# A change to a kernel

A Trainium2 kernel in Tile. Each change is traced through the code before it is run; then its result is given, and at the end why.

## The inputs

From the reference program:

~~~python
kernel_name = 'mk_sandwich_d1_jaxref_r4_36db59'
~~~

The reference program's inputs, by name, type and shape:

~~~text
L0_attn_x: float32 [8, 512, 512]
L0_attn_W_dkv: float32 [512, 128]
L0_attn_b_dkv: float32 [128]
L0_attn_W_dq: float32 [512, 128]
L0_attn_b_dq: float32 [128]
L0_attn_W_uk: float32 [128, 0]
L0_attn_b_uk: float32 [0]
L0_attn_W_uv: float32 [128, 512]
L0_attn_b_uv: float32 [512]
L0_attn_W_uq: float32 [128, 0]
L0_attn_b_uq: float32 [0]
L0_attn_W_qr: float32 [128, 512]
L0_attn_b_qr: float32 [512]
L0_attn_W_kr: float32 [512, 512]
L0_attn_b_kr: float32 [512]
L0_attn_W_o: float32 [512, 512]
L0_attn_b_o: float32 [512]
L0_ffn_SU_ug: float32 [512]
L0_ffn_SU_dp: float32 [2048]
L0_ffn_Wscale_ug: float32 [4096]
L0_ffn_Wscale_dp: float32 [512]
L0_ffn_W_up: float32 [2048, 512]
L0_ffn_W_gate: float32 [2048, 512]
L0_ffn_W_down: float32 [512, 2048]
~~~

## The kernel

This version passes the check below. Parts that the changes do not touch are left out, as marked.

~~~python
import math
from contextlib import ExitStack
import concourse.bass as bass
import concourse.tile as tile
from concourse import mybir
from concourse.bass import ds, ts
from concourse.masks import make_identity
from concourse._compat import with_exitstack
F32 = mybir.dt.float32
BF16 = mybir.dt.bfloat16
I32 = mybir.dt.int32
AF = mybir.ActivationFunctionType
ALU = mybir.AluOpType
AX = mybir.AxisListType
P = 128
NB, S, D = 8, 512, 512
DH, GH = 32, 4
NK = D // P
NT = S // P
INTER = 2048
NI = INTER // P
EPS = 1e-5
QSCALE = 1.0 / math.sqrt(DH)
C_BDKV, C_BDQ, C_BKR, C_BQR = 0, 1, 2, 6
C_SU, C_SUDP, C_WSU, C_WSG, C_BUV, C_END = 10, 14, 30, 46, 62, 66
# ... lines 26 to 45 left out
):
    nc = tc.nc
    PSUM = bass.MemoryType.PSUM
    const = ctx.enter_context(tc.tile_pool(name="const", bufs=1))
    stat = ctx.enter_context(tc.tile_pool(name="stat", bufs=12))
    dram = ctx.enter_context(tc.tile_pool(name="x1", bufs=1, space=bass.MemoryType.DRAM))
    x1d = [dram.tile([S, D], F32, name=f"x1d{b}", tag=f"x1d{b}") for b in range(NB)]
    ident = const.tile([P, P], F32, name="ident")
    make_identity(nc, ident)
    nhalf = const.tile([P, NT], F32, name="nhalf")
    nc.vector.memset(nhalf, -0.5)
    pv = const.tile([P, C_END], F32, name="pv")
    nc.gpsimd.dma_start(out=pv, in_=pvec)
    h128 = const.tile([P, P], F32, name="h128")
    wsdp_bc = const.tile([P, D], F32, name="wsdp_bc")
    su = const.tile([P, NK, 1], F32, name="su")
    wsu = const.tile([P, NI], F32, name="wsu")
    bqs = const.tile([P, NK], F32, name="bqs")
    def scales():
        nc.vector.tensor_scalar_mul(bqs, pv[:, C_BQR : C_BQR + NK], QSCALE)
        nc.vector.tensor_scalar_mul(su[:, :, 0], pv[:, C_SU : C_SU + NK], 1.0 / math.sqrt(D))
        nc.vector.tensor_mul(wsu, pv[:, C_WSU : C_WSU + NI], pv[:, C_SUDP : C_SUDP + NI])
        nc.vector.tensor_scalar_mul(wsu, wsu, 1.0 / math.sqrt(INTER))
    eps = const.tile([P, NT], F32, name="eps")
    nc.vector.memset(eps, EPS)
    zero = const.tile([P, NT], F32, name="zero")
    nc.vector.memset(zero, 0.0)
    qkv = ctx.enter_context(tc.tile_pool(name="a_qkv", bufs=2))
    xpool = ctx.enter_context(tc.tile_pool(name="a_x", bufs=1))
    xt_p = ctx.enter_context(tc.tile_pool(name="a_xt", bufs=2))
    def bn(dst, src, name):
        st = stat.tile([P, 6], F32, tag="st", name=f"st_{name}")
        nc.vector.bn_stats(out=st, in_=src)
        nc.vector.bn_aggr(out=dst, in_=st)
    def inverse_std(mv, n, name):
        rs = stat.tile([P, NT], F32, tag="rs", name=f"rs_{name}")
        nc.vector.tensor_add(rs[:, :n], mv[:, :n, 1], eps[:, :n])
        nc.gpsimd.tensor_tensor(rs[:, :n], rs[:, :n], nhalf[:, :n], ALU.pow)
        return rs
    def shift_of(mv, rs, n, name):
        sh = stat.tile([P, NT], F32, tag="sh", name=f"sh_{name}")
        nc.vector.tensor_mul(sh[:, :n], mv[:, :n, 0], rs[:, :n])
        nc.vector.tensor_sub(sh[:, :n], zero[:, :n], sh[:, :n])
        return sh
    NP = NB // 2
    NH = NI // 2
# ... lines 92 to 95 left out
    wdd = dram.tile([P, NI * D], F32, name="wdd", tag="wdd")
    def load_unit(p, i, what):
        u = units.index((p, i, what))
        pool, tag = (xpool, "x") if u % 3 == 0 else (xt_p, "xT")
        t = pool.tile([P, NT, D], F32, tag=tag, name=f"w_{p}_{i}_{what}")
        w = t.rearrange("p t d -> p (t d)").rearrange("p (s k m) -> p s k m", k=2, m=P)
        wt[p, i, what] = w
        if p > 0:
            nc.sync.dma_start(
                out=w[:, 0:7].rearrange("p s k m -> p (s k m)"), in_=wsd[i, what]
            )
            return
        for h in range(2):
            nc.sync.dma_start(
                out=w[:, 2 * h : 2 * h + 2].rearrange("p s k m -> p (s k) m"),
                in_=wsrc[what][:, ts(i + h * NH, P)].rearrange("(k p) m -> p k m", p=P),
            )
    def combine(i, what):
        w = wt[0, i, what]
        nc.gpsimd.tensor_add(w[:, S1], w[:, S3], w[:, A22])
        nc.gpsimd.tensor_sub(w[:, S3], w[:, A11], w[:, S3])
        nc.gpsimd.tensor_sub(w[:, S2], w[:, S1], w[:, A11])
        nc.gpsimd.tensor_sub(w[:, S4], w[:, A12], w[:, S2])
    def keep_unit(i, what):
        wsd[i, what] = dram.tile([P, 7 * 2 * P], F32, name=f"wsd_{i}_{what}", tag=f"wsd{i}{what}")
        nc.sync.dma_start(
            out=wsd[i, what], in_=wt[0, i, what][:, 0:7].rearrange("p s k m -> p (s k m)")
        )
    rows = [(b, t) for b in range(NB) for t in range(NT)]
    room = {}
    xrow, xflat, xb = {}, {}, {}
    def in_load(j):
        b, t = rows[j]
        xrow[j] = room["xin"](f"xin_{b}_{t}")
        nc.sync.dma_start(out=xrow[j], in_=x1d[b][ts(t, P), :])
    def in_stats(j):
        mv = stat.tile([P, NT, 2], F32, tag="mvf", name=f"mvf_{j}")
        bn(mv[:, 0, :], xrow[j], f"f{j}")
        xrow[j] = xrow[j], mv, inverse_std(mv, 1, f"f{j}")
    def in_norm(j):
        xr_, mv, rs = xrow[j]
        sh = shift_of(mv, rs, 1, f"f{j}")
        nc.scalar.activation(xr_, xr_, AF.Identity, bias=sh[:, 0:1], scale=rs[:, 0:1])
        xrow[j] = xr_
    def in_flip(j):
        ps = room["bank"](f"fxt_{j}").rearrange("p (k q) -> p k q", k=NK)
        for k in range(NK):
            nc.tensor.transpose(ps[:, k, :], xrow[j][:, ts(k, P)], ident)
        xflat[j] = room["flat"](f"xflat_{j}")
        nc.vector.tensor_mul(xflat[j], ps, su.to_broadcast([P, NK, P]))
    def in_had(j):
        b, t = rows[j]
        if t == 0:
            xb[b] = qkv.tile([P, NK, S], F32, tag=("kT", "qT")[b % 2], name=f"xb_{b}")
        ps = room["bank"](f"fxh_{j}").rearrange("p (k q) -> p k q", k=NK)
        nc.tensor.matmul(ps, lhsT=h128, rhs=xflat[j], start=True, stop=True)
        z, a = room["z"](f"xz_{j}"), room["a"](f"xa_{j}")
        nc.scalar.copy(z, ps)
        zv = z.rearrange("p (a t) q -> p a t q", t=2)
        av = a.rearrange("p (a t) q -> p a t q", t=2)
        nc.gpsimd.tensor_add(av[:, :, 0, :], zv[:, :, 0, :], zv[:, :, 1, :])
        nc.gpsimd.tensor_sub(av[:, :, 1, :], zv[:, :, 0, :], zv[:, :, 1, :])
        d = xb[b][:, :, ts(t, P)]
        nc.gpsimd.tensor_add(d[:, 0:2, :], a[:, 0:2, :], a[:, 2:4, :])
        nc.gpsimd.tensor_sub(d[:, 2:4, :], a[:, 0:2, :], a[:, 2:4, :])
    ops = {}
    def operand(p, k):
        b11, b21 = xb[2 * p][:, 0:2], xb[2 * p][:, 2:4]
        b12, b22 = xb[2 * p + 1][:, 0:2], xb[2 * p + 1][:, 2:4]
        if k == 0:
            ops[p] = {"B11": b11, "B21": b21, "B22": b22}
        o = ops[p]
        if k % 2 == 0:
            o["home"] = qkv.tile([P, NT, D], F32, tag="v", name=f"T{k + 1}_{p}")
        o[f"T{k + 1}"] = o["home"][:, 2 * (k % 2) : 2 * (k % 2) + 2]
        a, b = [(b12, b11), (b22, o.get("T1")), (b22, b12), (b21, o.get("T2"))][k]
        nc.vector.tensor_sub(o[f"T{k + 1}"], a, b)
    with ExitStack() as actx:
        wa = actx.enter_context(tc.tile_pool(name="wa", bufs=1))
        row = actx.enter_context(tc.tile_pool(name="a_row", bufs=4))
        cproj = actx.enter_context(tc.tile_pool(name="a_c", bufs=1))
        rp = actx.enter_context(tc.tile_pool(name="a_rope", bufs=3))
        pp = actx.enter_context(tc.tile_pool(name="a_p", bufs=1))
        fo = actx.enter_context(tc.tile_pool(name="a_fold", bufs=1))
        op = actx.enter_context(tc.tile_pool(name="a_o", bufs=2))
        sm = actx.enter_context(tc.tile_pool(name="a_sm", bufs=2))
        ps_s = actx.enter_context(tc.tile_pool(name="ps_s", bufs=3, space=PSUM))
        ps_o = actx.enter_context(tc.tile_pool(name="ps_o", bufs=1, space=PSUM))
        ps_f = actx.enter_context(tc.tile_pool(name="ps_f", bufs=1, space=PSUM))
        rdram = actx.enter_context(
            tc.tile_pool(name="rd", bufs=2, space=bass.MemoryType.DRAM)
# ... lines 187 to 189 left out
        def load_x(b, by=1):
            xs[b] = xpool.tile([P, NT, D], F32, tag="x", name=f"x{b}")
            xv = x[b].rearrange("(c p) d -> p c d", p=P)
            for c in range(0, NT, by):
                nc.sync.dma_start(out=xs[b][:, c : c + by, :], in_=xv[:, c : c + by, :])
        def load_row(b, t):
            xr[b, t] = row.tile([P, D], F32, tag="xr", name=f"xr_{b}_{t}", bufs=2)
            nc.sync.dma_start(out=xr[b, t], in_=x[b, ts(t, P), :])
        load_x(0)
        wdkv_sb = wa.tile([P, NK, P], F32, name="wdkv_sb")
        wdq_sb = wa.tile([P, NK, P], F32, name="wdq_sb")
        wkr_sb = wa.tile([P, NK, D], F32, name="wkr_sb")
        wuv_sb = wa.tile([P, D], F32, name="wuv_sb")
        wqr_sb = wa.tile([P, D], F32, name="wqr_sb")
        wo_sb = wa.tile([P, NK, D], F32, name="wo_sb")
        cs = wa.tile([P, 2, S], F32, name="cs")
# ... lines 206 to 211 left out
        nc.sync.dma_start(out=wo_sb, in_=wo.rearrange("(k p) m -> p k m", p=P))
        nc.sync.dma_start(out=h128, in_=had)
        nc.sync.dma_start(out=wsdp_bc, in_=ws_dp.partition_broadcast(P))
        ident_b = wa.tile([P, P], BF16, name="ident_b")
        ones_b = wa.tile([P, P], BF16, name="ones_b")
        ones_f = wa.tile([P, DH], F32, name="ones_f")
        bo3 = wa.tile([P, D], BF16, name="bo3")
        parts = []
        for i in range(2):
            parts.append(wa.tile([P, NT, GH, DH], BF16, name=f"parts{i}"))
# ... lines 222 to 224 left out
        def bank(wide, name):
            if wide or end:
                return ps_s.tile([P, 2, S], F32, tag="s", name=name)[:, 0, :]
            return ps_f.tile([P, S], F32, tag="f", name=name)
        made = []
        def out_bias_in():
            lin = rp.tile([P, S], F32, tag="lin", name="bo_in")
            nc.sync.dma_start(out=lin, in_=b_o.partition_broadcast(P))
            rep = rp.tile([P, S], F32, tag="rot", name="buv_rep", bufs=2)
            repv = rep.rearrange("p (k q) -> p k q", k=NK)
            for k in range(NK):
                nc.vector.tensor_scalar(
                    repv[:, k, :], ident, 0.0, pv[:, C_BUV + k : C_BUV + k + 1], ALU.mult, ALU.add
                )
            made.append((lin, repv))
        def out_bias():
            lin, repv = made.pop()
            ps = bank(False, "ps_bo")
            for k in range(NK):
                nc.tensor.matmul(
                    ps, lhsT=repv[:, k, :], rhs=wo_sb[:, k, :], start=(k == 0), stop=(k == NK - 1)
                )
            nc.vector.tensor_add(lin, ps, lin)
            hi = rp.tile([P, S], F32, tag="rot", name="bo_hi", bufs=2)
            def upper_row():
                nc.vector.tensor_single_scalar(
                    hi.bitcast(I32), lin.bitcast(I32), -65536, op=ALU.bitwise_and
                )
            upper_row()
            nc.vector.tensor_scalar_mul(bo3, hi, ident[:, 0:1])
            nc.vector.tensor_sub(lin, lin, hi)
            upper_row()
            nc.vector.scalar_tensor_tensor(bo3, hi, ident[:, 1:2], bo3, ALU.mult, ALU.add)
            nc.vector.tensor_sub(lin, lin, hi)
            nc.vector.scalar_tensor_tensor(bo3, lin, ident[:, 2:3], bo3, ALU.mult, ALU.add)
        stats = {}
        def x_stats(b, t):
            if t == 0:
                stats[b] = stat.tile([P, NT, 2], F32, tag="mvx", name=f"mvx_{b}")
            bn(stats[b][:, t, :], xs[b][:, t, :], f"x{b}_{t}")
            if t == NT - 1:
                stats[b] = stats[b], inverse_std(stats[b], NT, f"x{b}")
        def x_shift(b):
            mv, rs = stats[b]
            stats[b] = rs, shift_of(mv, rs, NT, f"x{b}")
        def x_norm(b, t):
            rs, sh = stats[b]
            xn[b, t] = row.tile([P, D], F32, tag="xn", name=f"xn_{b}_{t}", bufs=3)
            nc.scalar.activation(
                xn[b, t], xs[b][:, t, :], AF.Identity, bias=sh[:, t : t + 1], scale=rs[:, t : t + 1]
            )
        def x_flip(b, t, wide=False):
            if t == 0:
                xT[b] = xt_p.tile([P, NK, S], F32, tag="xT", name=f"xT_{b}")
            ps = bank(wide, f"xt_{b}_{t}").rearrange("p (k q) -> p k q", k=NK)
            for k in range(NK):
                nc.tensor.transpose(ps[:, k, :], xn[b, t][:, ts(k, P)], ident)
            def leave():
                nc.scalar.copy(xT[b][:, :, ts(t, P)], ps)
            if wide:
                return leave
            leave()
        def compress(b, what, wide=False):
            w, col = {"ckv": (wdkv_sb, C_BDKV), "cq": (wdq_sb, C_BDQ)}[what]
            ps = bank(wide, f"ps_{what}_{b}")
            for k in range(NK):
                nc.tensor.matmul(
                    ps, lhsT=w[:, k, :], rhs=xT[b][:, k, :], start=(k == 0), stop=(k == NK - 1)
                )
            c = cproj.tile([P, S], F32, tag=what, name=f"{what}_{b}")
            nc.scalar.activation(c, ps, AF.Identity, bias=pv[:, col : col + 1])
            cT[b, what] = c
        def rotate(dst, ps, bias, scale, name, second=None):
            lin = rp.tile([P, S], F32, tag="lin", name=f"lin_{name}")
            nc.scalar.activation(lin, ps, AF.Identity, bias=bias, scale=scale)
            def rest():
                rot = rp.tile([P, S], F32, tag="rot", name=f"rot_{name}", bufs=2)
                nc.vector.stream_shuffle(rot, lin, swap)
                nc.gpsimd.tensor_mul(lin, lin, cs[:, 0, :])
                (second or nc.gpsimd).tensor_mul(rot, rot, cs[:, 1, :])
                nc.gpsimd.tensor_add(dst, lin, rot)
            turns.append(rest)
        turns = []
        def turn():
            while turns:
                turns.pop(0)()
        def key(b, g, wide=False):
            if g == 0:
                kT[b] = qkv.tile([P, NK, S], F32, tag="kT", name=f"kT_{b}")
            ps = bank(wide, f"ps_k_{b}_{g}")
            for k in range(NK):
                nc.tensor.matmul(
                    ps,
                    lhsT=wkr_sb[:, k, ts(g, P)],
                    rhs=xT[b][:, k, :],
                    start=(k == 0),
                    stop=(k == NK - 1),
                )
            rotate(
                kT[b][:, g, :], ps, pv[:, C_BKR + g : C_BKR + g + 1], 1.0, f"k{b}_{g}",
                nc.vector if wide else None,
            )
        def query(b, g, wide=False):
            if g == 0:
                qT[b] = qkv.tile([P, NK, S], F32, tag="qT", name=f"qT_{b}")
            ps = bank(wide, f"ps_q_{b}_{g}")
            nc.tensor.matmul(
                ps, lhsT=wqr_sb[:, ts(g, P)], rhs=cT[b, "cq"], start=True, stop=True
            )
            rotate(
                qT[b][:, g, :], ps, bqs[:, g : g + 1], QSCALE, f"q{b}_{g}",
                nc.vector if wide else None,
            )
        def value(b, t, wide=False):
            if t == 0:
                vv[b] = qkv.tile([P, NT, D], F32, tag="v", name=f"v_{b}")
            ps = bank(wide, f"ps_v_{b}_{t}")
            nc.tensor.matmul(
                ps, lhsT=cT[b, "ckv"][:, ts(t, P)], rhs=wuv_sb, start=True, stop=True
            )
            nc.scalar.copy(vv[b][:, t, :], ps)
        NF = D // 16
        folds = []
        def fold_load(n):
            w = fo.tile([P, NI, NF], F32, tag="w", name=f"fw_{n}")
            nc.sync.dma_start(
                out=w, in_=w_downT[:, ts(n, NF)].rearrange("(c p) m -> p c m", p=P)
            )
            folds.append((n, w))
        def fold(n):
            _, w = folds.pop(0)
            ps = bank(False, f"fd_{n}").rearrange("p (c m) -> p c m", c=NI)
            nc.tensor.matmul(ps, lhsT=h128, rhs=w, start=True, stop=True)
            z = fo.tile([P, NI, NF], F32, tag="z", name=f"fz_{n}")
            a = fo.tile([P, NI, NF], F32, tag="a", name=f"fa_{n}")
            nc.scalar.copy(z, ps)
            def level(src, dst, h):
                sv = src.rearrange("p (a t b) n -> p a t (b n)", t=2, b=h)
                dv = dst.rearrange("p (a t b) n -> p a t (b n)", t=2, b=h)
                nc.vector.tensor_add(dv[:, :, 0, :], sv[:, :, 0, :], sv[:, :, 1, :])
                nc.vector.tensor_sub(dv[:, :, 1, :], sv[:, :, 0, :], sv[:, :, 1, :])
            def keep():
                nc.sync.dma_start(
                    out=wdd.rearrange("p (c m) -> p c m", c=NI)[:, :, ts(n, NF)], in_=w
                )
            levels.extend(
                [
                    lambda: level(z, a, 1),
                    lambda: level(a, z, 2),
                    lambda: level(z, a, 4),
                    lambda: level(a, w, 8),
                    keep,
                ]
            )
        levels = []
        brow, nms, pt, o_ps, o_sb, rec = {}, {}, {}, {}, {}, {}
        NG = NB * NK
        def row_max(n, qc):
            b, g = divmod(n, NK)
            if qc == 0:
                nms[n] = sm.tile([P, NT, GH], F32, tag="nm", name=f"nm_{n}")
            sp = [
                ps_s.tile([P, 2, S], F32, tag="s", name=f"s_{n}_{qc}_{h}") for h in range(2)
            ]
            for j in range(GH):
                rows = slice(j * DH, (j + 1) * DH)
                nc.tensor.matmul(
                    sp[j // 2][:, j % 2, :],
                    lhsT=qT[b][rows, g, ts(qc, P)],
                    rhs=kT[b][rows, g, :],
                    start=True,
                    stop=True,
                )
            for h in range(2):
                nc.vector.tensor_reduce(
                    nms[n][:, qc, 2 * h : 2 * h + 2], sp[h], AX.X, ALU.max, negate=True
                )
        def split(n):
            m, rest = parts[n % 2], nms[n]
            for i in range(2):
                nc.gpsimd.tensor_copy(m[:, :, :, i], rest)
                nc.gpsimd.tensor_sub(rest, rest, m[:, :, :, i])
            nc.gpsimd.tensor_copy(m[:, :, :, 2], rest)
        def bias_rows(n):
            ps = ps_f.tile([P, NT, P], BF16, tag="f", name=f"ps_b_{n}")
            for qc in range(NT):
                nc.tensor.transpose(
                    ps[:, qc, :], parts[n % 2][:, qc].rearrange("p j r -> p (j r)"), ident_b
                )
            brow[n] = sm.tile([P, NT, P], BF16, tag="brow", name=f"brow_{n}")
            nc.scalar.copy(brow[n], ps)
        def scores_t(n, c):
            b, g = divmod(n, NK)
            sp = [
                ps_s.tile([P, 2, S], F32, tag="s", name=f"t_{n}_{c}_{h}") for h in range(2)
            ]
            for j in range(GH):
                rows = slice(j * DH, (j + 1) * DH)
                nc.tensor.matmul(
                    sp[j // 2][:, j % 2, :],
                    lhsT=ones_b[rows, :],
                    rhs=brow[n][rows].rearrange("p t q -> p (t q)"),
                    start=True,
                    stop=False,
                )
            for j in range(GH):
                rows = slice(j * DH, (j + 1) * DH)
                nc.tensor.matmul(
                    sp[j // 2][:, j % 2, :],
                    lhsT=kT[b][rows, g, ts(c, P)],
                    rhs=qT[b][rows, g, :],
                    start=False,
                    stop=True,
                )
            for h in range(2):
                pt[n, c, h] = pp.tile(
                    [P, 2, S], F32, tag=f"p{c % 2}{h}", name=f"p_{n}_{c}_{h}", bufs=3 - c % 2
                )
                nc.scalar.activation(pt[n, c, h], sp[h], AF.Exp)
        def add_up(n, c):
            for j in range(GH):
                into = pt[n, c - 1, j // 2][:, j % 2, :]
                nc.gpsimd.tensor_add(into, into, pt[n, c, j // 2][:, j % 2, :])
        def weigh(n, c):
            b, g = divmod(n, NK)
            if c == 0:
                o_ps[n] = ps_o.tile([P, S], F32, tag="o", name=f"ops_{n}")
            for j in range(GH):
                nc.tensor.matmul(
                    o_ps[n][j * DH : (j + 1) * DH, :],
                    lhsT=vv[b][:, c, ds(g * P + j * DH, DH)],
                    rhs=pt[n, c, j // 2][:, j % 2, :],
                    start=(c == 0),
                    stop=(c == NT - 1),
                )
            if c == NT - 1:
                o_sb[n] = op.tile([P, S], F32, tag="osb", name=f"osb_{n}")
                nc.scalar.copy(o_sb[n], o_ps[n])
        def sums(n):
            ps = ps_f.tile([P, S], F32, tag="f", name=f"l_{n}")
            for c in (0, 2):
                for j in range(GH):
                    nc.tensor.matmul(
                        ps[j * DH : (j + 1) * DH, :],
                        lhsT=ones_f,
                        rhs=pt[n, c, j // 2][:, j % 2, :],
                        start=c == 0,
                        stop=c == 2,
                    )
            rec[n] = op.tile([P, S], F32, tag="rec", name=f"rec_{n}")
            if n == NG - 1:
                nc.vector.reciprocal(rec[n], ps)
                return
            nc.scalar.copy(rec[n], ps)
            lc[n] = sm.tile([P, S // DH], F32, tag="lc", name=f"lc_{n}")
            for j in range(GH):
                rows = slice(j * DH, (j + 1) * DH)
                nc.sync.dma_start(out=lc[n][rows, :], in_=rec[n][j * DH : j * DH + 1, :])
        def invert(n):
            rc = sm.tile([P, S // DH], F32, tag="rc", name=f"rc_{n}")
            nc.vector.reciprocal(rc, lc[n])
            rd = rdram.tile([GH, S], F32, tag="rd", name=f"rd_{n}")
            nc.sync.dma_start(out=rd.rearrange("j (c e) -> (j c) e", c=DH), in_=rc)
            for j in range(GH):
                rows = slice(j * DH, (j + 1) * DH)
                nc.sync.dma_start(out=rec[n][rows, :], in_=rd[j].partition_broadcast(DH))
        lc, oT, ys = {}, {}, {}
        def divide(n):
            b, g = divmod(n, NK)
            if g == 0:
                oT[b] = op.tile([P, NK, S], F32, tag="oT", name=f"oT_{b}", bufs=1)
            nc.vector.tensor_mul(oT[b][:, g, :], o_sb[n], rec[n])
        def out_part(ps, b, qc, k):
            if k == 0:
                nc.tensor.matmul(ps, lhsT=ones_b, rhs=bo3, start=True, stop=False)
            nc.tensor.matmul(
                ps,
                lhsT=oT[b][:, k, ts(qc, P)],
                rhs=wo_sb[:, k, :],
                start=False,
                stop=(k == NK - 1),
            )
        def out_copy(ps, b, qc):
            ys[b, qc] = row.tile([P, D], F32, tag="y", name=f"y_{b}_{qc}")
            nc.scalar.copy(ys[b, qc], ps)
        def out_proj(b, qc):
            ps = bank(False, f"ps_y_{b}_{qc}")
            for k in range(NK):
                out_part(ps, b, qc, k)
            out_copy(ps, b, qc)
        def out_stats(b, qc):
            mv = stat.tile([P, NT, 2], F32, tag="mvy", name=f"mvy_{b}_{qc}")
            bn(mv[:, 0, :], ys[b, qc], f"y{b}_{qc}")
            ys[b, qc] = ys[b, qc], (mv, inverse_std(mv, 1, f"y{b}_{qc}"))
            load_row(b, qc)
        def out_shift(b, qc):
            y, (mv, rs) = ys[b, qc]
            ys[b, qc] = y, rs, shift_of(mv, rs, 1, f"y{b}_{qc}")
        def residual(b, qc):
            y, rs, sh = ys.pop((b, qc))
            nc.scalar.activation(y, y, AF.Identity, bias=sh[:, 0:1], scale=rs[:, 0:1])
            nc.gpsimd.tensor_add(y, xr[b, qc], y)
            ys[b, qc] = y
        def store(b, qc):
            nc.sync.dma_start(out=x1d[b][ts(qc, P), :], in_=ys.pop((b, qc)))
        AHEAD = NT + 2
        awake = stat.tile([P, NT], F32, tag="sh", name="awake")
        nc.scalar.activation(awake, nhalf, AF.Exp)
        mv0, norm0 = [], []
        def first_shift(t):
            norm0[t] = norm0[t], shift_of(mv0[t], norm0[t], 1, f"x0_{t}")
        for t in range(NT):
            mv0.append(stat.tile([P, NT, 2], F32, tag="mvx", name=f"mvx_0_{t}"))
            bn(mv0[t][:, 0, :], xs[0][:, t, :], f"x0_{t}")
            norm0.append(inverse_std(mv0[t], 1, f"x0_{t}"))
            if t > 0:
                first_shift(t - 1)
        first_shift(NT - 1)
        leaves = []
        for t in range(NT):
            xn[0, t] = row.tile([P, D], F32, tag="xn", name=f"xn_0_{t}", bufs=3)
            rs, sh = norm0[t]
            nc.scalar.activation(
                xn[0, t], xs[0][:, t, :], AF.Identity, bias=sh[:, 0:1], scale=rs[:, 0:1]
            )
            if leaves:
                leaves.pop()()
            leaves.append(x_flip(0, t, True))
        leaves.pop()()
        load_x(1, NT)
        scales()
        nc.vector.memset(ones_b, 1.0)
        nc.vector.memset(ones_f, 1.0)
        nc.vector.tensor_copy(ident_b, ident)
        for m in parts:
            nc.vector.memset(m, 0.0)
        compress(0, "cq", True)
        key(0, 0, True)
        turn()
        query(0, 0, True)
        turn()
        compress(0, "ckv", True)
        key(0, 1, True)
        turn()
        query(0, 1, True)
        turn()
        for t in range(NT):
            x_stats(1, t)
        row_max(0, 0)
        value(0, 0)
        x_shift(1)
        row_max(0, 1)
        key(0, 2)
        row_max(0, 2)
        turn()
        query(0, 2)
        row_max(0, 3)
        split(0)
        for t in range(NT - 1):
            x_norm(1, t)
        turn()
        x_flip(1, 0)
        row_max(1, 0)
        row_max(1, 1)
        bias_rows(0)
        BETWEEN = {
            0: (x_flip, 1, 1), 2: (value, 0, 2), 4: (x_flip, 1, 2),
            8: (query, 1, 0), 10: (query, 1, 1), 12: (query, 1, 2),
        }
        BEHIND = {
            0: (value, 0, 1), 1: (key, 0, 3), 2: (query, 0, 3), 3: (value, 0, 3),
            4: (x_flip, 1, 3), 5: (compress, 1, "cq"), 6: (key, 1, 0), 7: (out_proj, -1, 0),
            8: (out_proj, -1, 1), 9: (out_proj, -1, 2), 10: (out_proj, -1, 3),
            11: (key, 1, 1), 12: (compress, 1, "ckv"), 13: (value, 1, 0), 14: (key, 1, 2),
            15: (x_flip, 2, 0),
        }
        OUT = {7: 0, 8: 1, 9: 2, 10: 3}
        def piece(table, b, i):
            if b == 0 and table is BEHIND and i == 7:
                out_bias_in()
            if b == 0 and table is BEHIND and i == 8:
                out_bias()
            if i in table:
                fn, d, what = table[i]
                if 0 <= b + d < NB:
                    fn(b + d, what)
            if table is BETWEEN and i in (6, 14):
                fold(2 * b + (i == 14))
            if b == NB - 1 and (i, table is BEHIND) in ENTRY:
                enter(*ENTRY[i, table is BEHIND])
        places = [
            (0, False), (4, False), (4, True), (5, True), (6, True), (8, False), (10, False),
            (11, True), (12, False), (12, True), (13, True), (14, True), (15, True),
        ]
        ENTRY = {place: divmod(s, 2) for s, place in enumerate(places)}
        room["xin"] = lambda name: row.tile([P, D], F32, tag="xn", name=name, bufs=3)
        room["flat"] = lambda name: rp.tile([P, S], F32, tag="lin", name=name).rearrange(
# ... lines 622 to 624 left out
        room["z"] = lambda name: rp.tile([P, S], F32, tag="rot", name=name, bufs=2).rearrange(
            "p (k q) -> p k q", k=NK
        )
        room["bank"] = lambda name: bank(False, name)
        def enter(j, had):
            if had:
                in_had(j)
                return
            in_flip(j)
            if j + 3 < 2 * NT:
                in_load(j + 3)
            if j + 1 < 2 * NT:
                in_norm(j + 1)
            if j + 2 < 2 * NT:
                in_stats(j + 2)
        def early(b, i):
            if b > 0 and i - 3 in OUT:
                residual(b - 1, OUT[i - 3])
            if b + 2 < NB:
                if 12 <= i < 15:
                    x_norm(b + 2, i - 12)
            if i == 1 and 0 < b + 1 < NB:
                x_norm(b + 1, 3)
        def later(b, i):
            if b > 0 and i - 1 in OUT:
                out_stats(b - 1, OUT[i - 1])
            if b > 0 and i - 2 in OUT:
                out_shift(b - 1, OUT[i - 2])
            if b > 0 and i - 5 in OUT:
                store(b - 1, OUT[i - 5])
            if b + 2 < NB:
                if i == 4:
                    load_x(b + 2, NT)
                elif 7 <= i < 11:
                    x_stats(b + 2, i - 7)
                elif i == 11:
                    x_shift(b + 2)
        for t in range(NG * NT):
            n, c = divmod(t, NT)
            b, i = divmod(t, NK * NT)
            if b == NB - 1 and i == NK * NT - AHEAD + 1:
                end.append(True)
            scores_t(n, c)
            early(b, i)
            turn()
            if c == 0 and n > 1:
                invert(n - 2)
            if c == 3 and n > 1:
                divide(n - 2)
            if t > 0:
                weigh(*divmod(t - 1, NT))
            if c % 2 == 1:
                add_up(n, c)
            if c == 1 and n > 0:
                sums(n - 1)
            elif c == NT - 1:
                if n + 1 < NG:
                    bias_rows(n + 1)
            else:
                piece(BETWEEN, b, i)
            u = t + AHEAD
            if u < NG * NT:
                row_max(*divmod(u, NT))
                if u % NT == NT - 1:
                    split(u // NT)
            turn()
            later(b, i)
            if levels:
                levels.pop(0)()
            if i in (2, 11):
                fold_load(2 * b + (i == 11))
            if b == NB - 2 and i == 13:
                for j in range(3):
                    in_load(j)
            elif b == NB - 2 and i == 14:
                in_stats(0)
            elif b == NB - 2 and i == 15:
                in_norm(0)
                in_stats(1)
            elif b == NB - 1 and 2 <= i < 5:
                load_unit(*units[i - 2])
            elif b == NB - 1 and i == 8:
                combine(*units[0][1:])
            piece(BEHIND, b, i)
            if n == NG - 1 and c == 2:
                invert(NG - 2)
        weigh(NG - 1, NT - 1)
        b = NB - 1
        last = [
            ps_s.tile([P, 2, S], F32, tag="s", name=f"ps_y_{b}_{h}") for h in range(2)
        ]
        last = [last[qc // 2][:, qc % 2, :] for qc in range(NT)]
        while levels:
            levels.pop(0)()
        in_had(6)
        for k in range(NK):
            if k == 1:
                in_flip(7)
            elif k == 2:
                in_had(7)
                divide(NG - 2)
                sums(NG - 1)
                divide(NG - 1)
            for qc in range(NT):
                out_part(last[qc], b, qc, k)
# ... lines 730 to 740 left out
    fw = fctx.enter_context(tc.tile_pool(name="fw", bufs=1, reuse_waits="tile"))
    fs = fctx.enter_context(tc.tile_pool(name="fs", bufs=1, reuse_waits="tile"))
    ps_y = fctx.enter_context(tc.tile_pool(name="ps_y", bufs=1, space=PSUM, reuse_waits="tile"))
    ps_u = fctx.enter_context(tc.tile_pool(name="ps_u", bufs=4, space=PSUM, reuse_waits="tile"))
    def ubank(name):
        return ps_u.tile([P, S], F32, tag="u", name=name)
    room["xin"] = lambda name: fs.tile([P, D], F32, tag="xin", name=name, bufs=3)
    for j in range(2 * NT, 2 * NT + 3):
        in_load(j)
    y0 = [fs.tile([P, D], F32, tag=f"fy{t}", name=f"fy_0_{t}") for t in range(NT)]
    r0 = [fs.tile([P, D], F32, tag=f"xres{t}", name=f"xres_0_{t}") for t in range(2)]
    psy0 = [ps_y.tile([P, D], F32, tag=f"y{t}", name=f"psy_0_{t}") for t in range(NT)]
    ubank("u0")
    wd = fw.tile([P, NI, D], F32, name="wd")
    def wd_load(i):
        for f in (i, i + NH):
            nc.sync.dma_start(out=wd[:, f, :], in_=wdd[:, ts(f, D)])
    room["flat"] = lambda name: fs.tile([P, NK, P], F32, tag="xflat", name=name)
    room["z"] = lambda name: fs.tile([P, NK, P], F32, tag="xz", name=name)
    room["a"] = lambda name: fs.tile([P, NK, P], F32, tag="xa", name=name)
    room["bank"] = ubank
    def product(p, i, what, n, slot, b):
        w, rhs = wt[p, i, what], ops[p][b]
        ps = ubank(f"{what}{n}_{p}_{i}")
        for k in range(2):
            nc.tensor.matmul(
                ps, lhsT=w[:, slot, k, :], rhs=rhs[:, k, :], start=k == 0, stop=k == 1
            )
        return ps
    gs = {}
    waiting = {b: [] for b in range(NB)}
    free = list(range(20))
    turn_of = [0]
    now = [0]
    def seven(p, i, what, filler):
        def temp(n):
            return fs.tile([P, S], F32, tag=n, name=f"{n}{what}_{p}_{i}")
        def use(c, b, half):
            f = i + half * NH
            if what == "g":
                wsg = pv[:, C_WSG + f : C_WSG + f + 1]
                s = fs.tile([P, S], F32, tag="sig", name=f"s_{b}_{f}", bufs=5)
# ... lines 783 to 785 left out
            else:
                home = free.pop(0)
                g = fs.tile([P, S], F32, tag=f"g{home}", name=f"g_{b}_{f}")
                nc.vector.scalar_tensor_tensor(
                    g, c, wsu[:, f : f + 1], gs.pop((b, f)), ALU.mult, ALU.mult
                )
                waiting[b].append((f, g, home, now[0]))
        bA, bB = 2 * p, 2 * p + 1
        m1, m5 = temp("m1"), temp("m5")
# ... lines 795 to 811 left out
    def down():
        b = turn_of[0]
        if b == NB - 1 or not waiting[b] or waiting[b][0][3] >= now[0]:
            return
        f, g, home, _ = waiting[b].pop(0)
        if b not in psy:
            psy[b] = 0, psy0 if b == 0 else [
                ps_y.tile([P, D], F32, tag=f"y{t}", name=f"psy_{b}_{t}") for t in range(NT)
# ... lines 820 to 830 left out
    def finish(b, ps):
        y = y0 if b == 0 else [
            fs.tile([P, D], F32, tag=f"fy{t}", name=f"fy_{b}_{t}") for t in range(NT)
# ... lines 834 to 836 left out
        def norms():
            mv = stat.tile([P, NT, 2], F32, tag="mvo", name=f"mvo_{b}", bufs=2)
            r = []
            for t in range(NT):
                r.append(
                    r0[t] if b == 0 and t < 2
                    else fs.tile([P, D], F32, tag=f"xres{t}", name=f"xres_{b}_{t}")
                )
                nc.sync.dma_start(out=r[t], in_=x1d[b][ts(t, P), :])
                bn(mv[:, t, :], y[t], f"o{b}_{t}")
            rs = inverse_std(mv, NT, f"o{b}")
            def close():
                sh = shift_of(mv, rs, NT, f"o{b}")
                for t in range(NT):
                    nc.scalar.activation(
                        y[t], y[t], AF.Identity, bias=sh[:, t : t + 1], scale=rs[:, t : t + 1]
                    )
                    nc.gpsimd.tensor_add(y[t], r[t], y[t])
                    nc.sync.dma_start(out=out[b, ts(t, P), :], in_=y[t])
            ends.append(close)
        ends.append(norms)
    def proceed():
        if ends:
            ends.pop(0)()
    CUTS = [0, 1, 2, 3, 5, 6, 8, 9, 10, 11, 12, 13, 14, 15, 16, 16, 16]
    FIRST_CUTS = [0, 0, 1, 2, 3, 5, 6, 8, 9, 10, 11, 12, 13, 14, 15, 16, 16]
    first = 2 * NT
    wd_load(0)
    wd_load(1)
    for u, (p, i, what) in enumerate(units):
        slot = u % (2 * NH)
        last = slot == 2 * NH - 1
        cuts = CUTS if p else FIRST_CUTS
        now[0] = u
        if 1 <= u and u + 2 < len(units):
            load_unit(*units[u + 2])
        if p == 0 and u + 1 < 2 * NH:
            combine(*units[u + 1][1:])
        def filler():
            down()
            proceed()
            if u == 0:
                in_stats(first)
                in_norm(first)
                in_stats(first + 1)
            if 0 < u < 4:
                wd_load(2 * u)
                wd_load(2 * u + 1)
            if p + 1 < NP:
                for s in range(cuts[slot], cuts[slot + 1]):
                    j = 2 * NT * (p + 1) + s // 2
                    if s % 2 == 0:
                        in_flip(j)
                        if j + 3 < len(rows):
                            in_load(j + 3)
                        if j + 1 < len(rows):
                            in_norm(j + 1)
                        if j + 2 < len(rows):
                            in_stats(j + 2)
                    else:
                        in_had(j)
                if last:
                    operand(p + 1, 0)
                    operand(p + 1, 1)
        seven(p, i, what, filler)
        if p == 0:
            keep_unit(i, what)
        if last and p + 1 < NP:
            operand(p + 1, 2)
            operand(p + 1, 3)
        down()
    b = NB - 1
    blocks = [(f, g) for f, g, _, _ in waiting[b]]
    def down_rows(ps, t, lo, hi):
        for n in range(lo, hi):
            f, g = blocks[n]
            nc.tensor.matmul(
                ps, lhsT=g[:, ts(t, P)], rhs=wd[:, f, :], start=n == 0, stop=n == NI - 1
            )
    def end_rows(ps, t, eng):
        y = fs.tile([P, D], F32, tag=f"fy{t}", name=f"fy_{b}_{t}")
        nc.vector.tensor_mul(y, ps, wsdp_bc)
        mv = stat.tile([P, NT, 2], F32, tag="mvf", name=f"mvz_{t}")
        bn(mv[:, 0, :], y, f"z{t}")
        rs = inverse_std(mv, 1, f"z{t}")
        sh = shift_of(mv, rs, 1, f"z{t}")
        nc.scalar.activation(y, y, AF.Identity, bias=sh[:, 0:1], scale=rs[:, 0:1])
        eng.tensor_add(y, rest[t], y)
        nc.sync.dma_start(out=out[b, ts(t, P), :], in_=y)
    now[0] = len(units)
    ps = ubank("psz_0")
    down_rows(ps, 0, 0, NI - 2)
# ... lines 929 to 934 left out
    for t in range(NT):
        rest.append(fs.tile([P, D], F32, tag=f"xres{t}", name=f"xres_{b}_{t}"))
        nc.sync.dma_start(out=rest[t], in_=x1d[b][ts(t, P), :])
    for t in range(NT):
        if t + 1 < NT:
            following = ubank(f"psz_{t + 1}")
            down_rows(following, t + 1, 0, NI)
        end_rows(ps, t, nc.vector if t == NT - 1 else nc.gpsimd)
        ps = following
def _rope_table():
    import numpy as np
    inv = np.float32(1.0) / np.float32(10000.0) ** (
        np.arange(0, DH, 2, dtype=np.float32) / np.float32(DH)
    )
    f = np.arange(S, dtype=np.float32)[:, None] * inv[None, :].astype(np.float32)
    emb = np.concatenate([f, f], axis=-1).T.astype(np.float64)
    sign = np.where(np.arange(DH) < DH // 2, -1.0, 1.0)[:, None]
    t = np.stack([np.cos(emb), np.sin(emb) * sign], axis=1).astype(np.float32)
    return np.ascontiguousarray(np.tile(t, (P // DH, 1, 1)))
def _hadamard():
    import numpy as np
    h = np.ones((1, 1), np.float32)
    while h.shape[0] < P:
        h = np.block([[h, h], [h, -h]])
    return np.ascontiguousarray(h.astype(np.float32))
def kernel(**inputs):
# ... lines 961 to 964 left out
    at = lambda n: a["L0_attn_" + n]
# ... lines 966 to 986 left out
    for name, v in given.items():
        v = np.ascontiguousarray(v)
        arrays[f"in_{name}"] = v
        args.append(
            nc.dram_tensor(f"in_{name}", v.shape, mybir.dt.from_np(v.dtype), kind="ExternalInput").ap()
        )
    args.append(nc.dram_tensor("out_0", (NB, S, D), F32, kind="ExternalOutput").ap())
# ... lines 994 to 998 left out
~~~

## The check

Each version is built for the chip and then run in the instruction-level simulator with its race detector on. The run must end, and the outputs must be finite and agree with the reference within bounds. A version can fail by a data race, a semaphore race, a deadlock, NaN or inf, wrong values, a read of memory that it has not written, or a refusal by the build. The simulator fills memory that was never written with NaN and refuses most reads of bytes that still belong to an earlier tile. Tile gives a tile its slot at its first write; tiles of one tag take their slots in the order in which the code first writes them, while other ready work may be reordered; a deadlock over slots is found when the kernel is built. The race detector takes semaphore waits and drains, with what follows from them, as order. Queue order serves between TensorE's matmuls and transposes, except in the row-tile case below; on another engine it does not order a compute instruction's write after an earlier compute instruction's read, whatever the distance. It also counts as data races, when nothing orders them, two engines on one PSUM bank and 32-partition quadrant, reads included; two matmuls from different row tiles of one tiling mode into one bank and quadrant; and two Pool instructions in which different Q7 cores both read or both write the same 16 partitions, the cores being counted from each operand's start partition. A wait on an engine's compute instruction covers its earlier compute instructions. Most reads of SBUF or PSUM bytes last written under another tensor's name are refused, padding included.

## Change 1, to the kernel above

~~~diff
--- before.py
+++ after.py
@@ -132,11 +132,26 @@
         mv = stat.tile([P, NT, 2], F32, tag="mvf", name=f"mvf_{j}")
         bn(mv[:, 0, :], xrow[j], f"f{j}")
         xrow[j] = xrow[j], mv, inverse_std(mv, 1, f"f{j}")
+    def in_shift(j):
+        xr_, mv, rs = xrow[j]
+        xrow[j] = xr_, rs, shift_of(mv, rs, 1, f"f{j}")
     def in_norm(j):
-        xr_, mv, rs = xrow[j]
-        sh = shift_of(mv, rs, 1, f"f{j}")
+        xr_, rs, sh = xrow[j]
         nc.scalar.activation(xr_, xr_, AF.Identity, bias=sh[:, 0:1], scale=rs[:, 0:1])
         xrow[j] = xr_
+    def in_step(j, had, n):
+        if had:
+            in_had(j)
+            if j + 2 < n:
+                in_shift(j + 2)
+            return
+        in_flip(j)
+        if j + 3 < n:
+            in_load(j + 3)
+        if j + 1 < n:
+            in_norm(j + 1)
+        if j + 2 < n:
+            in_stats(j + 2)
     def in_flip(j):
         ps = room["bank"](f"fxt_{j}").rearrange("p (k q) -> p k q", k=NK)
         for k in range(NK):
@@ -226,11 +241,11 @@
             if wide or end:
                 return ps_s.tile([P, 2, S], F32, tag="s", name=name)[:, 0, :]
             return ps_f.tile([P, S], F32, tag="f", name=name)
-        made = []
+        made, small = [], []
         def out_bias_in():
-            lin = rp.tile([P, S], F32, tag="lin", name="bo_in")
+            lin = row.tile([P, S], F32, tag="y", name="bo_in")
             nc.sync.dma_start(out=lin, in_=b_o.partition_broadcast(P))
-            rep = rp.tile([P, S], F32, tag="rot", name="buv_rep", bufs=2)
+            rep = row.tile([P, S], F32, tag="y", name="buv_rep")
             repv = rep.rearrange("p (k q) -> p k q", k=NK)
             for k in range(NK):
                 nc.vector.tensor_scalar(
@@ -245,18 +260,23 @@
                     ps, lhsT=repv[:, k, :], rhs=wo_sb[:, k, :], start=(k == 0), stop=(k == NK - 1)
                 )
             nc.vector.tensor_add(lin, ps, lin)
-            hi = rp.tile([P, S], F32, tag="rot", name="bo_hi", bufs=2)
+            hi = row.tile([P, S], F32, tag="y", name="bo_hi")
             def upper_row():
                 nc.vector.tensor_single_scalar(
                     hi.bitcast(I32), lin.bitcast(I32), -65536, op=ALU.bitwise_and
                 )
-            upper_row()
-            nc.vector.tensor_scalar_mul(bo3, hi, ident[:, 0:1])
-            nc.vector.tensor_sub(lin, lin, hi)
-            upper_row()
-            nc.vector.scalar_tensor_tensor(bo3, hi, ident[:, 1:2], bo3, ALU.mult, ALU.add)
-            nc.vector.tensor_sub(lin, lin, hi)
-            nc.vector.scalar_tensor_tensor(bo3, lin, ident[:, 2:3], bo3, ALU.mult, ALU.add)
+            def keep(src, r):
+                if r == 0:
+                    nc.vector.tensor_scalar_mul(bo3, src, ident[:, 0:1])
+                else:
+                    nc.vector.scalar_tensor_tensor(
+                        bo3, src, ident[:, r : r + 1], bo3, ALU.mult, ALU.add
+                    )
+            for r in range(2):
+                small.append(upper_row)
+                small.append(lambda r=r: keep(hi, r))
+                small.append(lambda: nc.vector.tensor_sub(lin, lin, hi))
+            small.append(lambda: keep(lin, 2))
         stats = {}
         def x_stats(b, t):
             if t == 0:
@@ -445,6 +465,10 @@
             for j in range(GH):
                 into = pt[n, c - 1, j // 2][:, j % 2, :]
                 nc.gpsimd.tensor_add(into, into, pt[n, c, j // 2][:, j % 2, :])
+        def add_pairs(n):
+            for h in range(2):
+                into = pt[n, 2, h]
+                nc.vector.tensor_add(into, into, pt[n, 0, h])
         def weigh(n, c):
             b, g = divmod(n, NK)
             if c == 0:
@@ -460,15 +484,15 @@
             if c == NT - 1:
                 o_sb[n] = op.tile([P, S], F32, tag="osb", name=f"osb_{n}")
                 nc.scalar.copy(o_sb[n], o_ps[n])
-        def sums(n):
+        def sums(n, parts=(2,)):
             ps = ps_f.tile([P, S], F32, tag="f", name=f"l_{n}")
-            for c in (0, 2):
+            for c in parts:
                 for j in range(GH):
                     nc.tensor.matmul(
                         ps[j * DH : (j + 1) * DH, :],
                         lhsT=ones_f,
                         rhs=pt[n, c, j // 2][:, j % 2, :],
-                        start=c == 0,
+                        start=c == parts[0],
                         stop=c == 2,
                     )
             rec[n] = op.tile([P, S], F32, tag="rec", name=f"rec_{n}")
@@ -558,6 +582,9 @@
         nc.vector.tensor_copy(ident_b, ident)
         for m in parts:
             nc.vector.memset(m, 0.0)
+        for t in range(NT):
+            x_stats(1, t)
+        x_shift(1)
         compress(0, "cq", True)
         key(0, 0, True)
         turn()
@@ -568,28 +595,24 @@
         turn()
         query(0, 1, True)
         turn()
-        for t in range(NT):
-            x_stats(1, t)
         row_max(0, 0)
         value(0, 0)
-        x_shift(1)
         row_max(0, 1)
         key(0, 2)
         row_max(0, 2)
-        turn()
         query(0, 2)
         row_max(0, 3)
+        turn()
         split(0)
-        for t in range(NT - 1):
+        for t in range(2):
             x_norm(1, t)
-        turn()
         x_flip(1, 0)
         row_max(1, 0)
         row_max(1, 1)
         bias_rows(0)
         BETWEEN = {
-            0: (x_flip, 1, 1), 2: (value, 0, 2), 4: (x_flip, 1, 2),
-            8: (query, 1, 0), 10: (query, 1, 1), 12: (query, 1, 2),
+            0: (x_flip, 1, 1), 1: (value, 0, 2), 4: (x_flip, 1, 2),
+            8: (query, 1, 0), 9: (query, 1, 1), 12: (query, 1, 2),
         }
         BEHIND = {
             0: (value, 0, 1), 1: (key, 0, 3), 2: (query, 0, 3), 3: (value, 0, 3),
@@ -599,19 +622,20 @@
             15: (x_flip, 2, 0),
         }
         OUT = {7: 0, 8: 1, 9: 2, 10: 3}
+        FOLDS = [3, 8, 13, 18, 24, 29] + [
+            NK * NT * b + i for b in range(2, NB - 1) for i in (5, 13)
+        ]
         def piece(table, b, i):
-            if b == 0 and table is BEHIND and i == 7:
-                out_bias_in()
             if b == 0 and table is BEHIND and i == 8:
                 out_bias()
             if i in table:
                 fn, d, what = table[i]
                 if 0 <= b + d < NB:
                     fn(b + d, what)
-            if table is BETWEEN and i in (6, 14):
-                fold(2 * b + (i == 14))
+            if table is BETWEEN and NK * NT * b + i in FOLDS:
+                fold(FOLDS.index(NK * NT * b + i))
             if b == NB - 1 and (i, table is BEHIND) in ENTRY:
-                enter(*ENTRY[i, table is BEHIND])
+                in_step(*ENTRY[i, table is BEHIND], 2 * NT)
         places = [
             (0, False), (4, False), (4, True), (5, True), (6, True), (8, False), (10, False),
             (11, True), (12, False), (12, True), (13, True), (14, True), (15, True),
@@ -626,25 +650,14 @@
             "p (k q) -> p k q", k=NK
         )
         room["bank"] = lambda name: bank(False, name)
-        def enter(j, had):
-            if had:
-                in_had(j)
-                return
-            in_flip(j)
-            if j + 3 < 2 * NT:
-                in_load(j + 3)
-            if j + 1 < 2 * NT:
-                in_norm(j + 1)
-            if j + 2 < 2 * NT:
-                in_stats(j + 2)
         def early(b, i):
             if b > 0 and i - 3 in OUT:
                 residual(b - 1, OUT[i - 3])
             if b + 2 < NB:
-                if 12 <= i < 15:
-                    x_norm(b + 2, i - 12)
-            if i == 1 and 0 < b + 1 < NB:
-                x_norm(b + 1, 3)
+                if i >= 14:
+                    x_norm(b + 2, i - 14)
+            if i < 2 and 0 < b + 1 < NB:
+                x_norm(b + 1, i + 2)
         def later(b, i):
             if b > 0 and i - 1 in OUT:
                 out_stats(b - 1, OUT[i - 1])
@@ -665,42 +678,56 @@
             if b == NB - 1 and i == NK * NT - AHEAD + 1:
                 end.append(True)
             scores_t(n, c)
-            early(b, i)
             turn()
             if c == 0 and n > 1:
                 invert(n - 2)
             if c == 3 and n > 1:
                 divide(n - 2)
+            last_steps = t + AHEAD >= NG * NT
+            if last_steps:
+                piece(BETWEEN, b, i)
             if t > 0:
                 weigh(*divmod(t - 1, NT))
             if c % 2 == 1:
                 add_up(n, c)
-            if c == 1 and n > 0:
+            if n == NG - 1:
+                if c == 1:
+                    sums(n - 1, (0, 2))
+            elif c == 2 and n > 0:
                 sums(n - 1)
-            elif c == NT - 1:
-                if n + 1 < NG:
-                    bias_rows(n + 1)
-            else:
+            if c == NT - 1 and n + 1 < NG:
+                bias_rows(n + 1)
+            if not last_steps:
                 piece(BETWEEN, b, i)
+            early(b, i)
             u = t + AHEAD
             if u < NG * NT:
                 row_max(*divmod(u, NT))
                 if u % NT == NT - 1:
                     split(u // NT)
             turn()
+            if c == 0 and 0 < n < NG - 1:
+                add_pairs(n - 1)
             later(b, i)
+            if b == 0 and i == 6:
+                out_bias_in()
             if levels:
                 levels.pop(0)()
-            if i in (2, 11):
-                fold_load(2 * b + (i == 11))
-            if b == NB - 2 and i == 13:
+            elif small:
+                small.pop(0)()
+            if t + 3 in FOLDS:
+                fold_load(FOLDS.index(t + 3))
+            if b == NB - 2 and i == 12:
                 for j in range(3):
                     in_load(j)
+            elif b == NB - 2 and i == 13:
+                in_stats(0)
+                in_stats(1)
             elif b == NB - 2 and i == 14:
-                in_stats(0)
+                in_shift(0)
+                in_shift(1)
             elif b == NB - 2 and i == 15:
                 in_norm(0)
-                in_stats(1)
             elif b == NB - 1 and 2 <= i < 5:
                 load_unit(*units[i - 2])
             elif b == NB - 1 and i == 8:
@@ -723,7 +750,7 @@
             elif k == 2:
                 in_had(7)
                 divide(NG - 2)
-                sums(NG - 1)
+                sums(NG - 1, (0, 2))
                 divide(NG - 1)
             for qc in range(NT):
                 out_part(last[qc], b, qc, k)
@@ -877,24 +904,16 @@
             proceed()
             if u == 0:
                 in_stats(first)
+                in_stats(first + 1)
+                in_shift(first)
+                in_shift(first + 1)
                 in_norm(first)
-                in_stats(first + 1)
             if 0 < u < 4:
                 wd_load(2 * u)
                 wd_load(2 * u + 1)
             if p + 1 < NP:
                 for s in range(cuts[slot], cuts[slot + 1]):
-                    j = 2 * NT * (p + 1) + s // 2
-                    if s % 2 == 0:
-                        in_flip(j)
-                        if j + 3 < len(rows):
-                            in_load(j + 3)
-                        if j + 1 < len(rows):
-                            in_norm(j + 1)
-                        if j + 2 < len(rows):
-                            in_stats(j + 2)
-                    else:
-                        in_had(j)
+                    in_step(2 * NT * (p + 1) + s // 2, s % 2, len(rows))
                 if last:
                     operand(p + 1, 0)
                     operand(p + 1, 1)
~~~

### Trace

1. Hunks in order.
 - `in_shift`, `in_norm`, `in_step`: the shift moves out of `in_norm`, and the row pipeline gets one driver. Tags "sh", "mvf".
 - `out_bias_in`/`out_bias`: `bo_in`, `buv_rep`, `bo_hi` move from `rp` "lin"/"rot" to `row` "y" (4 slots of [P,512] F32). The seven Vector steps that build `bo3` are queued in `small`.
 - `add_pairs`, `sums(n, parts)`: pair sums are merged on Vector, and `sums` reads only `pt[n,2,h]`. Tags "p0h", "f".
 - Prologue: `x_stats(1,t)`, `x_shift(1)` and `turn()` move, and two `x_norm` are done instead of three.
 - `BETWEEN`: value(0,2) moves to i=1 and query(1,1) to i=9. `FOLDS` replaces i in (6,14).
 - `enter` is removed; `early` is retimed.
 - Main loop: `piece(BETWEEN)`, `early`, `sums` and `add_pairs` move; `small` is popped; fold loads are placed at t+3.
 - Tail and FFN filler: `sums(NG - 1, (0, 2))` and `in_step`.

2. Row pipeline: is a shift always made before `in_norm(j)`, which unpacks `xr_, rs, sh`? At b=6, i=12 loads 0..2, i=13 stats 0 and 1, i=14 shifts 0 and 1, i=15 norms 0. At b=7, place 0 gives flip(0), load(3), norm(1), stats(2). Place 1 gives had(0), shift(2). Place 2 gives flip(1), norm(2). Last, had(5) is s=11 and makes shift(7), and flip(6) at s=12 makes norm(7). `in_had(6)`, `in_flip(7)` and `in_had(7)` follow outside. In the FFN, `first` and `first + 1` are both shifted at u=0, and later rows follow the same alternation. `if j + 2 < n: in_shift(j + 2)` closes it.

3. Prologue and xn tag (3 slots): x_norm(1,0), (1,1), then x_flip(1,0). At t=0 `piece(BETWEEN)` flips (1,1), then `early` norms (1,2); t=1 norms (1,3); flips (1,2) and (1,3) come at t=4. In steady state norms 0 and 1 of b+2 come at i=14 and 15, with flip 0 at i=15 behind. Each flip follows its norm. load_x(b+2) at i=4 follows the last x_norm at i=1. Two pending rotations (key(0,2), query(0,2)) fit three "lin" slots. No fault.

4. `add_pairs`: do the pairs still hold the whole sum? For n: c=1 gives p0+=p1, c=3 gives p2+=p3 after weigh(n,2). At c=0 of n+1, weigh(n,3) has been issued, and then `nc.vector.tensor_add(into, into, pt[n, 0, h])`. sums(n) at c=2 reads p2. Tag p0h has 3 slots: p(n,0), p(n,2), p(n+1,0); p(n+1,2) needs p(n,0), whose last reader is `add_pairs` at c=0 of n+1. p(n+2,0) needs p(n,2), last read by sums at c=2. All earlier in the code. For n=31, `0 < n < NG - 1` skips add_pairs(30), and `sums(n - 1, (0, 2))` reads both. sums(31) likewise. `start=c == parts[0]` opens the group with c=2 when parts is (2,), which also stops. invert(n-2) at c=0 follows sums(n-2) at c=2 of n-1. Closed. The operands are fp32 SBUF, legal on Vector.

5. Query/value retiming: row_max for n=5 starts at u=20, t=14; query(1,1) is at t=9 and key(1,1) at t=11. weigh(0,2) is at t=3; value(0,2) is at t=1. These hold.

6. Fold schedule. `FOLDS` has 6 + 5*2 = 16 entries: 3, 8, 13, 18, 24, 29, 37, 45, 53, ... and D/NF = 512/32 = 16, so the counts agree. Loads come at t=0, 5, 10, .... Tag "w" has one slot. fw_1 is to be written at t=5, while `level(a, w, 8)` and `keep` for fw_0 are popped at t=6 and t=7. Does the load wait on something that waits on it? Its slot waits for `keep` of fw_0, which needs only z and a of fold 0. Other ready work may go ahead, so the load is delayed and there is no cycle. fold(1) at t=8 follows.

7. `levels` occupancy, which now gates `small`. Each fold extends `levels` by 5, and the fold is in `piece(BETWEEN)`, before the pop of the same t.
 - t=3: 5 pushed; pops at t=3,4,5,6,7.
 - t=8: 5 pushed; pops at 8..12.
 - t=13: pops 13..17.
 - t=18: pops 18..22.
 - t=23: empty. This is the first `elif small` step.
 - t=24: pops 24..28. t=29: pops 29..33.
 - t=34, 35, 36: empty. t=37: pops 37..41. t=42, 43, 44: empty.

8. `small`: it is filled by `out_bias()` at b=0, i=8, t=8, in `piece(BEHIND)`. Its order is upper_row, keep(hi,0), sub, upper_row, keep(hi,1), sub, keep(lin,2). By step 7 these run at t=23, 34, 35, 36, 42, 43, 44. The only printed writers of `bo3` are in `keep`, the first being `nc.vector.tensor_scalar_mul(bo3, src, ident[:, 0:1])` at t=34.

9. When is `bo3` first read? `7: (out_proj, -1, 0)` in `BEHIND` runs when b + d >= 0: b=1, i=7, t=23. `out_proj(0, 0)` calls `out_part` with k=0: `nc.tensor.matmul(ps, lhsT=ones_b, rhs=bo3, start=True, stop=False)`. At t=23 the pop before it ran only `upper_row`, which writes `hi`. So out_proj(0,0..3) at t=23..26 read `bo3` before t=34. Before the change all seven Vector steps were inside `out_bias` at t=8, fifteen steps ahead of the read.

10. Could Tile move the write ahead? Dependencies follow traced order: the reads come first, and the write at t=34 becomes a write after those reads. No schedule gives the four matmuls written bytes. Could an unprinted line fill `bo3`? Its declaration `bo3 = wa.tile([P, D], BF16, name="bo3")` is followed by a few left-out lines. In the passing code the first `keep`-like step overwrote the whole tile, so no fill was needed, and the memsets for neighbouring `parts` and `ones_b` are printed elsewhere without `bo3`. If a fill existed, batch 0 would lose its output bias, which would be a value error instead.

11. Tag "y", 4 slots: bo_in, buv_rep, bo_hi, then y_0_0 at t=23. y_0_1 can take the slot of buv_rep, last read by the matmuls of t=8. y_0_2 waits for y_0_0, whose residual (t=26) and store (t=28) need nothing of y_0_2. A cycle would need slots handed out strictly in turn: y_0_1 on bo_in, bo_in on `keep`, `keep` on the reads of `bo3`, those on bank "f", that on y_0_1. A free pool avoids it.

12. Weighing: the read in step 9 is certain on every schedule. A tile with no earlier write has no slot or contents of its own; its bytes are never-written NaN or an earlier tile's. Forecast: refusal or failure for reading unwritten memory, ahead of the NaN it would bring and of the possible slot cycle of step 11.

Verdict before the run: it reads memory that it has not written, or goes out of bounds (chance of passing: 4 in 100).

### Result

The version deadlocked.

~~~text
DeadlockException: Deadlock detected!
Tile fw_1_679 (needed by I-680, InstDMACopy from kernel.py::370) is waiting for a slot of tag 'w' of pool 'a_fold' (bufs=1); all of that tag's slots are held by fw_0_454.
Tile t_2_0_1_792 (needed by I-795, InstMatmult from kernel.py::443) is waiting for a slot of tag 's' of pool 'ps_s' (bufs=3); all of that tag's slots are held by s_3_1_0_778, s_3_1_1_779, t_2_0_0_791.
If the tiles on a line above must be live at the same time, raise bufs= for their tag or give some of them another tag.
  line 1013, in kernel: with tile.TileContext(nc) as tc:
~~~

## Why change 1 failed

Another version passed the same check. Against the failing version:

~~~diff
--- before.py
+++ after.py
@@ -625,6 +625,7 @@
         FOLDS = [3, 8, 13, 18, 24, 29] + [
             NK * NT * b + i for b in range(2, NB - 1) for i in (5, 13)
         ]
+        READ = [0] + [max(f + 4, g - 3) for f, g in zip(FOLDS, FOLDS[1:])]
         def piece(table, b, i):
             if b == 0 and table is BEHIND and i == 8:
                 out_bias()
@@ -713,10 +714,10 @@
                 out_bias_in()
             if levels:
                 levels.pop(0)()
-            elif small:
+            if small:
                 small.pop(0)()
-            if t + 3 in FOLDS:
-                fold_load(FOLDS.index(t + 3))
+            if t in READ:
+                fold_load(READ.index(t))
             if b == NB - 2 and i == 12:
                 for j in range(3):
                     in_load(j)
~~~

The message names the pair: `fw_1_679` waits for the only slot of tag 'w', held by `fw_0_454`. In the failing version `fold_load(FOLDS.index(t + 3))` loads fw_1 at t=5, because FOLDS[1] is 8. fold(0) runs at t=3 and queues five steps, popped at t=3 to 7: `lambda: level(a, w, 8)` writes fw_0 at t=6 and `keep` stores it at t=7. The load is therefore issued while two later steps that access the tile it displaces are still to come, and `keep` sits behind it on the same `nc.sync` queue.

The rest is likely, since the message does not name it. `bo_in`, loaded on `nc.sync` at t=6, is stuck too. `buv_rep` follows it in tag "y", so Vector stops before the t=6 level and before the reduces of `s_3_1_0` and `s_3_1_1` at t=7. That matches the second line.

Rule: under `tc.manual_schedule()`, which this kernel uses, the last access of a bufs=1 tile must not be issued behind the first write of the next tile of its tag on the same engine, nor depend on anything that is.

`READ` cures it: max(3 + 4, 8 - 3) = 7, and `levels.pop(0)()` precedes the load at t=7. The original kernel folded at i=6 and 14 and loaded at 11 and 2, each after `keep`.

On a chip. The build stops while the instructions are being ordered, so no program exists and nothing reaches a chip.

The trace in hindsight. Step 6 went wrong. It set down the right pair, load at t=5 against accesses at t=6 and 7, then closed it with "Other ready work may go ahead, so the load is delayed and there is no cycle." That assumed `keep` could pass the waiting load. Both are `nc.sync.dma_start`, and the load is issued first. The same step noted that the slot waits for `keep`, so the cycle was already on the page.

Step 11 considered a cycle over tag "y" and dismissed it with "A free pool avoids it"; it never asked what `bo_in`'s DMA stands behind at t=6. Its "y_0_2 waits for y_0_0" was likely a second cycle by the rule above, though the build stopped before it: with `bo_in` and `bo_hi` held to t=44 and 43, the copy into y_0_2 is issued on `nc.scalar` at t=25, ahead of the residual of y_0_0 on the same queue at t=26.

The forecast of step 9 counts correctly: `small` runs at t=23, 34, 35, 36, 42, 43, 44, while `out_proj(0, 0)` reads `bo3` at t=23. It was not run, because the build stopped first. The passing version does not have it: `if small:` pops at t=9 to 15, all seven before t=23. Step 12 ranked that read above a fault that stops the build.

To carry over. When a change moves a load into a bufs=1 tag, list by step the last access of the old tile, deferred callbacks included, and check that it is issued before the new load, above all when both are DMAs on one queue.
